# Single-pass F32R transposes of probabilities, x1 and h through overlaid views, with an exactness comparison folded into the last output tile

A Trainium2 kernel in raw Bass, reviewed for correctness before it was run.

## The reference

~~~python
import numpy as np
import jax
import jax.numpy as jnp
def _softmax(x, axis=-1):
    return jax.nn.softmax(x, axis=axis)
def _gelu(x):
    return jax.nn.gelu(x, approximate=True)
def _silu(x):
    return jax.nn.silu(x)
def _sigmoid(x):
    return jax.nn.sigmoid(x)
def _layernorm(x, axis=-1, eps=1e-05):
    m = jnp.mean(x, axis=axis, keepdims=True)
    v = jnp.var(x, axis=axis, keepdims=True)
    return (x - m) / jnp.sqrt(v + eps)
def _scatter_add(tgt, idx, src, axis=0):
    return tgt.at[idx].add(src)
def _segment_sum(src, seg, n):
    return jax.ops.segment_sum(src, seg, n)
kernel_name = 'mk_seq_postln_d1_jaxref_r4_e1f632'
def setup_inputs(seed: int=0):
    np.random.seed(seed)
    _w = jnp.asarray
    def _L0_attn_setup():
        import jax, jax.numpy as jnp
        import numpy as np
        GAMMA = 0.9
        SCALE_BASE = 512.0
        def _xpos(x, downscale=False):
            B, L, D = x.shape
            half = D // 2
            scale_vec = (jnp.arange(0, D, 2, dtype=jnp.float32) + 0.4 * D) / (1.4 * D)
            power = jnp.arange(L, dtype=jnp.float32) / SCALE_BASE
            scale = scale_vec[None, :] ** power[:, None]
            if downscale:
                scale = 1.0 / scale
            inv_freq = 1.0 / 10000.0 ** (jnp.arange(half, dtype=jnp.float32) / half)
            sinusoid = jnp.arange(L, dtype=jnp.float32)[:, None] * inv_freq[None, :]
            sin = jnp.repeat(jnp.sin(sinusoid) * scale, 2, axis=-1)
            cos = jnp.repeat(jnp.cos(sinusoid) * scale, 2, axis=-1)
            x_even = x[..., 0::2]
            x_odd = x[..., 1::2]
            rot = jnp.stack((-x_odd, x_even), axis=-1).reshape(x.shape)
            return x * cos + rot * sin
        def _get_D(seq_len):
            n = jnp.arange(seq_len, dtype=jnp.float32)[:, None]
            m = jnp.arange(seq_len, dtype=jnp.float32)[None, :]
            D = GAMMA ** jnp.abs(n - m)
            return D
        key = jax.random.key(seed)
        k1, k2, k3, k4 = jax.random.split(key, 4)
        B, L, H, Dh = (8, 512, 256, 256)
        X = jax.random.normal(k1, (B, L, H), dtype=jnp.float32)
        W_Q = jax.random.normal(k2, (H, Dh), dtype=jnp.float32) / H
        W_K = jax.random.normal(k3, (H, Dh), dtype=jnp.float32) / H
        W_V = jax.random.normal(k4, (H, Dh), dtype=jnp.float32) / H
        return {'X': X, 'W_Q': W_Q, 'W_K': W_K, 'W_V': W_V}
    _L0_attn_in = _L0_attn_setup()
    def _L0_ffn_setup():
        import jax, jax.numpy as jnp
        import numpy as np
        BLOCK = 16
        _GRID = jnp.array([0.0, 0.5, 1.0, 1.5, 2.0, 3.0, 4.0, 6.0], dtype=jnp.float32)
        _MID = jnp.array([0.25, 0.75, 1.25, 1.75, 2.5, 3.5, 5.0], dtype=jnp.float32)
        def fp4_quant_dequant(x):
            shape = x.shape
            xb = x.reshape(shape[:-1] + (shape[-1] // BLOCK, BLOCK))
            scale = jnp.max(jnp.abs(xb), axis=-1, keepdims=True) / 6.0
            scale = jnp.maximum(scale, jnp.float32(1e-12))
            xn = xb / scale
            idx = jnp.searchsorted(_MID, jnp.abs(xn))
            q = _GRID[idx] * jnp.sign(xn) * scale
            return q.reshape(shape)
        def fp4_linear(x, w):
            xq = fp4_quant_dequant(x)
            wq = fp4_quant_dequant(w)
            return jnp.einsum('bsk,nk->bsn', xq, wq)
        key = jax.random.key(seed)
        k1, k2, k3, k4 = jax.random.split(key, 4)
        H, I = (256, 704)
        x = jax.random.normal(k1, (4, 1024, H), dtype=jnp.float32)
        w_gate = jax.random.normal(k2, (I, H), dtype=jnp.float32) * 0.02
        w_up = jax.random.normal(k3, (I, H), dtype=jnp.float32) * 0.02
        w_down = jax.random.normal(k4, (H, I), dtype=jnp.float32) * 0.02
        return {'x': x, 'w_gate': w_gate, 'w_up': w_up, 'w_down': w_down}
    _L0_ffn_in = _L0_ffn_setup()
    _d = {'L0_attn_X': _L0_attn_in['X'], 'L0_attn_W_Q': _L0_attn_in['W_Q'], 'L0_attn_W_K': _L0_attn_in['W_K'], 'L0_attn_W_V': _L0_attn_in['W_V'], 'L0_ffn_w_gate': _L0_ffn_in['w_gate'], 'L0_ffn_w_up': _L0_ffn_in['w_up'], 'L0_ffn_w_down': _L0_ffn_in['w_down']}
    _x0 = _d['L0_attn_X']
    _d['L0_attn_X'] = jax.random.normal(jax.random.fold_in(jax.random.key(seed), 1), (8, 1024, 256), dtype=_x0.dtype)
    del _x0
    return _d
def reference(L0_attn_X, L0_attn_W_Q, L0_attn_W_K, L0_attn_W_V, L0_ffn_w_gate, L0_ffn_w_up, L0_ffn_w_down):
    def _L0_attn_ref(X, W_Q, W_K, W_V):
        import jax, jax.numpy as jnp
        import numpy as np
        GAMMA = 0.9
        SCALE_BASE = 512.0
        def _xpos(x, downscale=False):
            B, L, D = x.shape
            half = D // 2
            scale_vec = (jnp.arange(0, D, 2, dtype=jnp.float32) + 0.4 * D) / (1.4 * D)
            power = jnp.arange(L, dtype=jnp.float32) / SCALE_BASE
            scale = scale_vec[None, :] ** power[:, None]
            if downscale:
                scale = 1.0 / scale
            inv_freq = 1.0 / 10000.0 ** (jnp.arange(half, dtype=jnp.float32) / half)
            sinusoid = jnp.arange(L, dtype=jnp.float32)[:, None] * inv_freq[None, :]
            sin = jnp.repeat(jnp.sin(sinusoid) * scale, 2, axis=-1)
            cos = jnp.repeat(jnp.cos(sinusoid) * scale, 2, axis=-1)
            x_even = x[..., 0::2]
            x_odd = x[..., 1::2]
            rot = jnp.stack((-x_odd, x_even), axis=-1).reshape(x.shape)
            return x * cos + rot * sin
        def _get_D(seq_len):
            n = jnp.arange(seq_len, dtype=jnp.float32)[:, None]
            m = jnp.arange(seq_len, dtype=jnp.float32)[None, :]
            D = GAMMA ** jnp.abs(n - m)
            return D
        B, L, H = X.shape
        D = _get_D(L)
        Q = _xpos(X @ W_Q)
        K = _xpos(X @ W_K, downscale=True)
        V = X @ W_V
        scores = jnp.einsum('bqd,bkd->bqk', Q, K)
        p_attn = jax.nn.softmax(scores, axis=-1)
        p_attn = p_attn * D[None, :, :]
        return jnp.einsum('bqk,bkv->bqv', p_attn, V)
    def _L0_ffn_ref(x, w_gate, w_up, w_down):
        import jax, jax.numpy as jnp
        import numpy as np
        BLOCK = 16
        _GRID = jnp.array([0.0, 0.5, 1.0, 1.5, 2.0, 3.0, 4.0, 6.0], dtype=jnp.float32)
        _MID = jnp.array([0.25, 0.75, 1.25, 1.75, 2.5, 3.5, 5.0], dtype=jnp.float32)
        def fp4_quant_dequant(x):
            shape = x.shape
            xb = x.reshape(shape[:-1] + (shape[-1] // BLOCK, BLOCK))
            scale = jnp.max(jnp.abs(xb), axis=-1, keepdims=True) / 6.0
            scale = jnp.maximum(scale, jnp.float32(1e-12))
            xn = xb / scale
            idx = jnp.searchsorted(_MID, jnp.abs(xn))
            q = _GRID[idx] * jnp.sign(xn) * scale
            return q.reshape(shape)
        def fp4_linear(x, w):
            xq = fp4_quant_dequant(x)
            wq = fp4_quant_dequant(w)
            return jnp.einsum('bsk,nk->bsn', xq, wq)
        gate = fp4_linear(x, w_gate)
        y = fp4_linear(x, w_up)
        h = jax.nn.silu(gate) * y
        return fp4_linear(h, w_down)
    x = L0_attn_X
    x = _layernorm(x + _L0_attn_ref(x, L0_attn_W_Q, L0_attn_W_K, L0_attn_W_V), axis=-1)
    x = _layernorm(x + _L0_ffn_ref(x, L0_ffn_w_gate, L0_ffn_w_up, L0_ffn_w_down), axis=-1)
    return x
_drawn_inputs = setup_inputs
def setup_inputs(seed=0):
    import zlib
    import numpy as np
    out = dict(_drawn_inputs(seed))
    spreads = {}
    factors = {'L0_attn_W_Q': 8.0, 'L0_attn_W_K': 8.0, 'L0_attn_W_V': 8.0}
    for name, (base, spread) in spreads.items():
        noise = np.random.default_rng([zlib.crc32(name.encode()), seed]).standard_normal(out[name].shape)
        drawn = base * np.exp(spread * noise) if base else spread * noise
        out[name] = jnp.asarray(drawn.astype(out[name].dtype))
    for name, factor in factors.items():
        out[name] = (out[name] * factor).astype(out[name].dtype)
    return out
~~~

## The kernel before

This version passed the check below.

Parts that the change does not touch are left out, as marked.

~~~python
from contextlib import ExitStack
import concourse.bass as bass
from concourse import mybir
F32 = mybir.dt.float32
F32R = mybir.dt.float32r
ALU = mybir.AluOpType
ACT = mybir.ActivationFunctionType
AX_X = mybir.AxisListType.X
NB = 8
L = 1024
D = 256
F = 704
P = 128
QB = 16
NT = L // P
TILES = NB * NT
DH = D // P
CW = 512
FC = 6
FP = FC * P
FH = F // 2
LAST = F - (FC - 1) * P
GAMMA = 0.9
EPS = 1e-5
DTW = 2 * L - P
MAGIC = 2.0 ** 22
SUBNORMAL = 1.5
FLOOR = SUBNORMAL * MAGIC
TIES_DOWN = 1.0 + 2.0 ** -22
MIN_SCALE = 1e-12
LAG = 5
OPEN = 3
BLOCKS = 5
LAST_TILE = TILES - 1
SPLIT = (384, 320)
SPLIT_AT = (0, 384)
# ... lines 37 to 62 left out
def build(nc, x, xt, wq, wk, wv, wg, wu, wd, decay, rope, ident_in, out):
# ... lines 64 to 66 left out
    with ExitStack() as ctx:
        def sb(name, shape, dt=F32):
            return ctx.enter_context(nc.sbuf_tensor(name, shape, dt))
        def sb_before(name, shape):
            with nc.sbuf_tensor(name, shape, F32) as t:
                return t
        def ps(name, shape):
            return ctx.enter_context(nc.psum_tensor(name, shape, F32))
        def sem(name):
            return ctx.enter_context(nc.semaphore(name))
# ... lines 77 to 82 left out
        w_first = sb_before("first_gate_up", [P, 2, 2, 2 * D])
        k_h = sb("k_h", [P, 2 * DH * L], F32R)
        w_last = sb_before("last_gate_up", [P, 2, 2 * D])
        k_l = sb("k_l", [P, 2 * DH * L], F32R)
        w_down = sb_before("first_down", [P, 2, FP])
        v_h = sb("v_h", [P, 2 * NT * D], F32R)
        rope_first = sb_before("first_rope", [P, 4, CW])
        v_l = sb("v_l", [P, 2 * NT * D], F32R)
        q_h = sb("q_h", [P, 2, DH, CW], F32R)
        q_l = sb("q_l", [P, 2, DH, CW], F32R)
        xt_h = sb("xt_h", [P, DH, CW], F32R)
        xt_l = sb("xt_l", [P, DH, CW], F32R)
        pt_h = sb("pt_h", [P, NT, P], F32R)
        pt_l = sb("pt_l", [P, NT, P], F32R)
        xqt_h = sb("xqt_h", [P, DH, P], F32R)
        xqt_l = sb("xqt_l", [P, DH, P], F32R)
        ht_h = sb("ht_h", [P, FC, P], F32R)
        ht_l = sb("ht_l", [P, FC - 1, P], F32R)
        ident = sb("ident_sb", [P, P])
        decay_t = sb("decay_t", [P, DTW])
        rope_t = sb("rope_t", [P, 4, CW])
        xin = sb("xin", [P, DH, CW])
        xres = sb("xres", [P, D])
        prob = sb("prob", [P, L])
        rot_a = sb("rot_a", [P, 2, CW])
        rot_b = sb("rot_b", [P, 2, CW])
        x1 = sb("x1", [P, 4, D])
        xv = sb("xv", [P, D])
        th = sb("th", [P, 2, FH])
        h = sb("h", [P, 2, FP])
        r2 = sb("r2", [P, D])
        yout = sb("yout", [P, D])
        nmax = sb("nmax", [P, 2])
        esum = sb("esum", [P, 2])
        rinv = sb("rinv", [P, 1])
        nm1 = sb("nm1", [P, 1])
        sq1 = sb("sq1", [P, 1])
        ve1 = sb("ve1", [P, 1])
        rs1 = sb("rs1", [P, 1])
        nm2 = sb("nm2", [P, 1])
        sq2 = sb("sq2", [P, 1])
        ve2 = sb("ve2", [P, 1])
        rs2 = sb("rs2", [P, 1])
        nb2 = sb("nb2", [P, 1])
        xsc = sb("xsc", [P, 3, D // QB])
        hsc = sb("hsc", [P, 3, F // QB])
        mhalf = sb("mhalf", [P, 1])
        ps_s = ps("ps_s", [P, 2, CW])
# ... lines 131 to 239 left out
        last_tanh_done = sem("last_tanh_done")
        last_silu_done = sem("last_silu_done")
        last_h_done = sem("last_h_done")
        last_hmax_done = sem("last_hmax_done")
        last_hscale_done = sem("last_hscale_done")
        last_hinv_done = sem("last_hinv_done")
        last_hn_done = sem("last_hn_done")
        last_habs_done = sem("last_habs_done")
        last_hshift_done = sem("last_hshift_done")
        last_hgrid_done = sem("last_hgrid_done")
        last_hcopy_done = sem("last_hcopy_done")
        last_hq_done = sem("last_hq_done")
        last_ht_done = sem("last_ht_done")
        last_hth_done = sem("last_hth_done")
        last_htl_done = sem("last_htl_done")
        last_y_done = sem("last_y_done")
        last_r2_done = sem("last_r2_done")
        last_out_done = sem("last_out_done")
        block = ctx.enter_context(nc.Block())
        def x_magnitude_at(i):
            if i == LAST_TILE:
                return ps_o[:, D:2 * D]
            return ps_s[:, 0, 0:D] if i == LAST_TILE - 1 else ps_y[:, D:2 * D]
        def xqt_at(i):
            return x_magnitude_at(i).rearrange("p (h n) -> p h n", h=DH)
        def gate_up_at(i, r):
            return (ps_s if r == 1 and i >= LAST_TILE - 1 else ps_g)[:, :, 0:SPLIT[r] if i == LAST_TILE else FH]
        last_y = ps_g[:, 1, 0:D]
        last_out = rot_b[:, 0, 0:D]
        last_moments = (rot_b[:, 1, 0:6], rot_b[:, 1, 8:14])
        last_ve = (rot_b[:, 1, 24:25], rot_b[:, 1, 28:29])
        last_mean = (rot_b[:, 1, 16:18], rot_b[:, 1, 20:22])
        last_rs = (rot_b[:, 1, 32:33], rot_b[:, 1, 36:37])
        last_scales = [rot_b[:, 1, 128 * (r + 1):128 * (r + 1) + 3 * (SPLIT[r] // QB)]
                       .rearrange("p (a n) -> p a n", a=3) for r in range(2)]
        last_th = [rot_a[:, r, 0:SPLIT[r]] for r in range(2)]
        last_h = [h[:, LAST_TILE % 2, SPLIT_AT[r]:SPLIT_AT[r] + SPLIT[r]] for r in range(2)]
# ... lines 277 to 296 left out
        WG = FC + 3
# ... lines 298 to 319 left out
        def _(sp):
# ... lines 321 to 335 left out
            sp.dma_start(rope_t[:], rope[1]).then_inc(rope_in, 16)
            sp.dma_start(ident[:], ident_in).then_inc(ident_arrived, 16)
            sp.dma_start(w_down[:, :, 0:F], wd.rearrange("(u p) n -> p u n", p=P)).then_inc(w_arrived[3], 16)
            sp.dma_start(decay_t[:], decay).then_inc(decay_arrived, 16)
# ... lines 340 to 358 left out
            for s in range(TILES + LAG):
                step(s)
            sp.wait_ge(last_out_done, 1)
            sp.dma_start(out_tiles[LAST_TILE], last_out).then_inc(out_stored, 16)
            sp.wait_ge(out_stored, 16 * TILES)
        @block.tensor
        def _(pe):
            def product(dst, terms, last_inc, start=True, stop=True):
                n = len(terms)
                for i, (a_h, a_l, b_h, b_l) in enumerate(terms):
                    pe.matmul(dst, a_h, b_h, start=(start and i == 0), stop=False)
                    pe.matmul(dst, a_h, b_l, start=False, stop=False)
                    mm = pe.matmul(dst, a_l, b_h, start=False, stop=(stop and i == n - 1))
                if last_inc is not None:
                    mm.then_inc(last_inc, 1)
            def transposes(dst, sources, done):
                for i, src in enumerate(sources):
                    r = src.shape[0]
                    mm = pe.transpose(dst[:, i, 0:r], src, ident[0:r, 0:r])
                mm.then_inc(done, 1)
            def project(which, bank, xs, done):
                for m in range(2):
                    cols = slice(which * D + m * P, which * D + (m + 1) * P)
                    product(bank[:, m, :],
                            [(wqkv_h[:, a, cols], wqkv_l[:, a, cols], xs[0][:, a, :], xs[1][:, a, :])
                             for a in range(DH)], done if m == 1 else None)
            def values(bank, xs, done):
                for n in range(4):
                    rows = slice(n * P, (n + 1) * P)
                    product(bank[:, n // 2, (n % 2) * D:(n % 2 + 1) * D],
                            [(xs[0][:, a, rows], xs[1][:, a, rows], wqkv_h[:, a, 2 * D:], wqkv_l[:, a, 2 * D:])
                             for a in range(DH)], done if n % 2 else None)
            def weight_transposes(g):
                if g < FC:
                    pe.wait_ge(wquant_done, g // 2 + 1)
                    r = LAST if g == FC - 1 else P
                    sources = [w_values(g // 2)[0:r, g % 2, n * P:(n + 1) * P] for n in range(4)]
                else:
                    pe.wait_ge(wquant_done, BLOCKS)
# ... lines 398 to 411 left out
                        pe.wait_ge(first_kql_done[1], 2)
                    if i == 0 and kc == 1:
                        pe.wait_ge(first_kql_done[2], 2)
                    wait(pe, kql_done, 4 * b + j // 4)
                    wait(pe, exp_done, i)
                    def key(t, a):
                        at = half_of(b) * (DH * L) + a * L + kc * CW
                        return t[:, at:at + CW]
                    cols = slice((j % 4) * P, (j % 4 + 1) * P)
                    product(ps_s[:, kc, :],
                            [(q_h[:, j // 4, a, cols], q_l[:, j // 4, a, cols], key(k_h, a), key(k_l, a))
                             for a in range(DH)], s_done if kc == 1 else None)
            def prob_transposes(i, g):
                if live(i):
                    wait(pe, decayed, 2 * i + g + 1)
                    wait(pe, htl_done, 2 * (i - 3) + g + 1)
                    if i == 0:
                        pe.wait_ge(first_vl_done[1], 1)
                    transposes(ps_t[:, g], [prob[:, n * P:(n + 1) * P] for n in range(4 * g, 4 * g + 4)], pt_done)
            def over_keys(i, tiles):
                def val(t, n):
                    at = half_of(i // NT) * (NT * D) + n * D
                    return t[:, at:at + D]
                return [(pt_h[:, n, :], pt_l[:, n, :], val(v_h, n), val(v_l, n)) for n in tiles]
            def values_product_first(i):
                if live(i):
                    wait(pe, ptl_done, 2 * i + 1)
                    wait(pe, vl_done, 2 * (i // NT))
                    wait(pe, x1_done, i)
                    if i == 0:
                        pe.wait_ge(first_vl_done[0], 1)
                        pe.wait_ge(wgrid_done, BLOCKS)
                    product(ps_o[:, 0:D], over_keys(i, range(NT // 2)), None, stop=False)
            def values_product_second(i):
                if live(i):
                    wait(pe, ptl_done, 2 * i + 2)
                    product(ps_o[:, 0:D], over_keys(i, range(NT // 2, NT)), o_done, start=False)
            def x1_transposes(i):
                if live(i):
                    wait(pe, xq_done, i + 1)
                    transposes(xqt_at(i), [xv[:, a * P:(a + 1) * P] for a in range(DH)], xqt_done)
            def gate_up(i, r):
                if live(i):
                    wait(pe, xqtl_done, i + 1)
                    if r == 1 and i == LAST_TILE - 1:
                        wait(pe, exp_done, TILES)
                    else:
                        wait(pe, h_done, 2 * i + r)
                    if i == 0:
                        pe.wait_ge(wtl_done, FC)
                    for g in range(2):
                        cols = slice(r * FH, (r + 1) * FH)
                        product(gate_up_at(i, r)[:, g],
                                [(xqt_h[:, a, :], xqt_l[:, a, :], wgu_h[:, a, g, cols], wgu_l[:, a, g, cols])
                                 for a in range(DH)], gu_done if g == 1 else None)
            def h_transposes(i, g):
                if live(i):
                    wait(pe, hq_done, 2 * i + g + 1)
                    if g == 0 and live(i + 2):
                        wait(pe, ptl_done, 2 * (i + 2) + 2)
                    transposes(ps_t[:, g], [h[:, i % 2, n * P:(n + 1) * P] for n in ((0, 1, 2, 3), (4, 5))[g]],
                               ht_done)
            def down(i):
                if live(i):
                    wait(pe, htl_done, 2 * i + 2)
                    wait(pe, r2_done, i)
                    if i + 2 < LAST_TILE - 1:
                        wait(pe, xqtl_done, i + 3)
                    if i == 0:
                        pe.wait_ge(wtl_done, WG)
                    product(ps_y[:, 0:D], [(ht_h[:, n, :], ht_l[:, n, :], wd_h[:, n, :], wd_l[:, n, :])
                                           for n in range(FC - 1)], None, stop=False)
                    pe.matmul(ps_y[:, 0:D], ht_h[:, FC - 1, :], wd_h[:, FC - 1, :], start=False, stop=False)
                    pe.matmul(ps_y[:, 0:D], ht_h[:, FC - 1, :], wd_l[:, FC - 1, :], start=False, stop=True)\
                        .then_inc(y_done, 1)
            def last_gate_up(r):
                wait(pe, xqtl_done, TILES)
                wait(pe, h_done, 2 * LAST_TILE - 1 + r)
                for g in range(2):
                    cols = slice(SPLIT_AT[r], SPLIT_AT[r] + SPLIT[r])
                    product(gate_up_at(LAST_TILE, r)[:, g],
                            [(xqt_h[:, a, :], xqt_l[:, a, :], wgu_h[:, a, g, cols], wgu_l[:, a, g, cols])
                             for a in range(DH)], last_gu_done if g == 1 else None)
            def last_h_transposes(r):
                pe.wait_ge(last_hq_done, r + 1)
                wait(pe, htl_done, 2 * LAST_TILE)
                transposes(ps_t[:, r], [h[:, LAST_TILE % 2, n * P:(n + 1) * P] for n in range(3 * r, 3 * r + 3)],
                           last_ht_done)
            def last_down(r):
                pe.wait_ge(last_htl_done, r + 1)
                if r == 0:
                    product(last_y, [(last_ht_h[:, n, :], last_ht_l[:, n, :], wd_h[:, n, :], wd_l[:, n, :])
                                     for n in range(3)], None, stop=False)
                else:
                    product(last_y, [(last_ht_h[:, n, :], last_ht_l[:, n, :], wd_h[:, n, :], wd_l[:, n, :])
                                     for n in range(3, FC - 1)], None, start=False, stop=False)
                    pe.matmul(last_y, last_ht_h[:, FC - 1, :], wd_h[:, FC - 1, :], start=False, stop=False)
                    pe.matmul(last_y, last_ht_h[:, FC - 1, :], wd_l[:, FC - 1, :], start=False, stop=True)\
                        .then_inc(last_y_done, 1)
            def project_next(which, c):
                if c == 1:
                    pe.wait_ge(first_xl_done[1], 1)
                else:
                    pe.wait_ge(xtl_done, c - 1)
                project(which, ps_g, (xt_h, xt_l), k_done if which else q_done)
# ... lines 517 to 627 left out
            values_product_first(last)
            values_product_second(last)
            gate_up(last - 1, 0)
            gate_up(last - 1, 1)
            down(last - 3)
            x1_transposes(last)
            h_transposes(last - 2, 0)
            h_transposes(last - 2, 1)
            last_gate_up(0)
            last_gate_up(1)
            down(last - 2)
            h_transposes(last - 1, 0)
            h_transposes(last - 1, 1)
            down(last - 1)
            last_h_transposes(0)
            last_h_transposes(1)
            last_down(0)
            last_down(1)
        @block.scalar
        def _(act):
            def first_weight_high(n):
                act.wait_ge(wqkv_arrived[n], 16)
                act.copy(wqkv_h[:, :, first_w_at[n]], first_w[n].rearrange("p (a n) -> p a n", a=DH))\
                    .then_inc(wqkvh_done, 1)
            def first_x_high(c):
                act.wait_ge(first_x_arrived[c], 16)
                nc.scalar.copy(first_xt[c][0], first_x[c]).then_inc(first_xh_done[c], 1)
            def first_rotated_high(r, a):
                act.wait_ge(first_rot_done[r], a + 1)
                nc.scalar.copy(first_turned(q_h if r == 1 else k_h, r, a), first_cos[r][:, a, :])\
                    .then_inc(first_kqh_done[r], 1)
            def first_values_high(c):
                act.wait_ge(first_p_done[3 + c], 2)
                at = half_of(0) * (NT * D) + c * 4 * D
                nc.scalar.copy(v_h[:, at:at + 4 * D], first_v_bank[c].rearrange("p a n -> p (a n)"))\
                    .then_inc(first_vh_done[c], 1)
            def weight_magnitude(m):
# ... lines 665 to 667 left out
            def weight_high(g):
# ... lines 669 to 673 left out
                else:
                    m = g - FC
                    dst = wd_h[:, 2 * m:2 * m + 2, :].rearrange("p c (a n) -> p c a n", a=2)
                    src = w_bank(g).rearrange("p (c a) n -> p c a n", c=2)
                nc.scalar.copy(dst, src).then_inc(wth_done, 1)
            def new_x_high(c):
                act.wait_ge(q_done, c - 1)
# ... lines 681 to 708 left out
            def probs_high(i, g):
                if live(i):
                    wait(act, o_done, i)
                    wait(act, pt_done, 2 * i + g + 1)
                    nc.scalar.copy(pt_h[:, 4 * g:4 * g + 4, :], ps_t[:, g]).then_inc(pth_done, 1)
            def x_magnitude(i):
                if live(i):
# ... lines 716 to 722 left out
                    if i == 0:
                        act.wait_ge(wgrid_done, BLOCKS)
                    nc.scalar.activation(x_magnitude_at(i), xv[:], ACT.Abs, scale=MAGIC).then_inc(xabs_done, 1)
            def h_magnitude(i):
                if live(i):
# ... lines 728 to 733 left out
            def x1_high(i):
                if live(i):
                    wait(act, xqt_done, i + 1)
                    wait(act, gu_done, 2 * i)
                    nc.scalar.copy(xqt_h[:], xqt_at(i)).then_inc(xqth_done, 1)
            def exponential(i):
                if live(i):
                    wait(act, max_done, i + 1)
                    wait(act, pt_done, 2 * i)
                    wait(act, rinv_done, i - 1)
                    if i == 0:
# ... lines 745 to 778 left out
            def h_high(i):
                if live(i):
                    wait(act, y_done, i)
                    wait(act, ht_done, 2 * i + 1)
                    nc.scalar.copy(ht_h[:, 0:4, :], ps_t[:, 0]).then_inc(hth_done, 1)
                    wait(act, ht_done, 2 * i + 2)
                    nc.scalar.copy(ht_h[:, 4:FC, :], ps_t[:, 1, 0:2]).then_inc(hth_done, 1)
            def last_tanh(r):
                act.wait_ge(last_gu_done, r + 1)
# ... lines 788 to 796 left out
            def last_h_high(r):
                act.wait_ge(last_ht_done, r + 1)
                nc.scalar.copy(last_ht_h[:, 3 * r:3 * r + 3, :], ps_t[:, r, 0:3]).then_inc(last_hth_done, 1)
            for n, w in enumerate((wk, wq)):
                act.dma_start(first_w[n].rearrange("p (a n) -> p a n", a=DH), w.rearrange("(a p) n -> p a n", p=P))\
# ... lines 802 to 967 left out
        def _(dve):
# ... lines 969 to 972 left out
            def first_weight_low(n):
                dve.wait_ge(wqkvh_done, n + 1)
                tt(wqkv_l[:, :, first_w_at[n]], first_w[n].rearrange("p (a n) -> p a n", a=DH),
                   wqkv_h[:, :, first_w_at[n]].bitcast(F32), ALU.subtract).then_inc(wqkvl_done, 1)
            def first_x_low():
                dve.wait_ge(first_xh_done[0], 1)
                tt(first_xt[0][1], first_x[0], first_xt[0][0].bitcast(F32), ALU.subtract)\
                    .then_inc(first_xl_done[0], 1)
            def first_multiply(r, i):
# ... lines 982 to 989 left out
                tab = first_table[r][:, i, :].unsqueeze(1).to_broadcast([P, 2, CW])
                tt((first_cos, first_sin)[i][r], first_bank[r], tab, ALU.mult).then_inc(first_mul_done[r], 1)
            def first_turn(r, a):
                dve.wait_ge(first_mul_done[r], 2)
                tt(first_cos[r][:, a, :], first_cos[r][:, a, :], first_sin[r][:, 1 - a, :],
                   ALU.add if a else ALU.subtract).then_inc(first_rot_done[r], 1)
            def first_values_low(c):
                dve.wait_ge(first_vh_done[c], 1)
# ... lines 998 to 1009 left out
            def weight_scales(m):
                dve.wait_ge(wmax_done, m + 1)
                nc.vector.tensor_scalar(w_scale(m, 1), w_scale(m, 2), TIES_DOWN / 6.0, MIN_SCALE, ALU.mult, ALU.max)
                nc.vector.tensor_scalar(w_scale(m, 0), w_scale(m, 2), 1.0 / (6.0 * TIES_DOWN), MIN_SCALE / TIES_DOWN,
                                        ALU.mult, ALU.max).then_inc(wscale_done, 1)
            def weight_reciprocals(m):
                dve.wait_ge(wscale_done, m + 1)
                nc.vector.reciprocal(w_scale(m, 1), w_scale(m, 1)).then_inc(winv_done, 1)
            def weight_shift(m):
                dve.wait_ge(wabs_done, m + 1)
                stt(out=w_values(m), in0=w_magnitude(m), scalar=FLOOR, in1=w_values(m), op0=ALU.max,
                    op1=ALU.add).then_inc(wshift_done, 1)
            def weight_grid(m):
                dve.wait_ge(wshift_done, m + 1)
                stt(out=w_values(m), in0=w_magnitude(m), scalar=FLOOR, in1=w_values(m), op0=ALU.max,
                    op1=ALU.subtract).then_inc(wgrid_done, 1)
            def weight_low(g):
                dve.wait_ge(wth_done, g + 1)
# ... lines 1028 to 1032 left out
                else:
# ... lines 1034 to 1036 left out
                    src = w_bank(g).rearrange("p (c a) n -> p c a n", c=2)
                tt(dst, src, hi.bitcast(F32), ALU.subtract).then_inc(wtl_done, 1)
            def rot_mul(which, c, i):
                n = rotation_count(which, c)
# ... lines 1041 to 1046 left out
                tab = rope_t[:, 2 * which + i, :].unsqueeze(1).to_broadcast([P, 2, CW])
                tt((rot_a, rot_b)[i][:], ps_g[:], tab, ALU.mult).then_inc(rotmul_done, 1)
            def v_low(c, i):
                wait(dve, vh_done, 2 * (c - 2) + i + 1)
                at = half_of(c // 2) * (NT * D) + ((c % 2) * 4 + 2 * i) * D
                ins = tt(v_l[:, at:at + 2 * D], ps_g[:, i, :], v_h[:, at:at + 2 * D].bitcast(F32), ALU.subtract)
                if i == 1:
                    ins.then_inc(vl_done, 1)
            def block_max(src, sc, done):
                nc.vector.tensor_reduce(sc[:, 2, :], blocks(src), AX_X, ALU.max,
                                        apply_absolute_value=True).then_inc(done, 1)
            def block_scales(sc, done):
                nc.vector.tensor_scalar(sc[:, 0, :], sc[:, 2, :], TIES_DOWN / 6.0, MIN_SCALE * TIES_DOWN, ALU.mult,
                                        ALU.max).then_inc(done, 1)
            def reciprocals(sc, done):
                nc.vector.reciprocal(sc[:, 1, :], sc[:, 0, :]).then_inc(done, 1)
            def silu(i, r):
                if live(i):
                    wait(dve, tanh_done, 2 * i + r + 1)
                    stt(out=th[:, r, :], in0=th[:, r, :], scalar=1.0, in1=gate_up_at(i, r)[:, 0],
                        op0=ALU.add, op1=ALU.mult).then_inc(silu_done, 1)
                    wait(dve, silu_done, 2 * i + r + 1)
                    wait(dve, ht_done, 2 * i - 2)
                    if i < 2:
                        dve.wait_ge(first_kql_done[1], 2)
                    stt(out=h[:, i % 2, r * FH:(r + 1) * FH], in0=th[:, r, :], scalar=0.5,
                        in1=gate_up_at(i, r)[:, 1], op0=ALU.mult, op1=ALU.mult).then_inc(h_done, 1)
            def h_max(i):
                if live(i):
# ... lines 1076 to 1088 left out
            def h_shift(i):
                if live(i):
                    hv = h[:, i % 2, 0:F]
                    wait(dve, habs_done, i + 1)
                    stt(out=hv, in0=he, scalar=FLOOR, in1=hv, op0=ALU.max, op1=ALU.add).then_inc(hshift_done, 1)
            def h_grid(i):
                if live(i):
                    hv = h[:, i % 2, 0:F]
                    wait(dve, hshift_done, i + 1)
                    stt(out=hv, in0=he, scalar=FLOOR, in1=hv, op0=ALU.max, op1=ALU.subtract).then_inc(hgrid_done, 1)
            def h_low(i, g):
                if live(i):
# ... lines 1101 to 1108 left out
            def probs_low(i, g):
                if live(i):
                    wait(dve, pth_done, 2 * i + g + 1)
                    tt(pt_l[:, 4 * g:4 * g + 4, :], ps_t[:, g], pt_h[:, 4 * g:4 * g + 4, :].bitcast(F32),
                       ALU.subtract).then_inc(ptl_done, 1)
            def x_shift(i):
                if live(i):
                    wait(dve, xabs_done, i + 1)
                    stt(out=xv[:], in0=x_magnitude_at(i), scalar=FLOOR, in1=xv[:], op0=ALU.max,
                        op1=ALU.add).then_inc(xshift_done, 1)
            def x_grid(i):
                if live(i):
# ... lines 1121 to 1123 left out
            def xqt_low(i):
                if live(i):
                    wait(dve, xqth_done, i + 1)
                    tt(xqt_l[:], xqt_at(i), xqt_h[:].bitcast(F32), ALU.subtract).then_inc(xqtl_done, 1)
            def row_inverse(i):
                if live(i):
                    wait(dve, exp_done, i + 1)
                    nc.vector.reciprocal(rinv[:], esum[:, i % 2:i % 2 + 1]).then_inc(rinv_done, 1)
            def row_max(i):
                if live(i):
# ... lines 1134 to 1137 left out
            def first_residual(i):
                if live(i):
# ... lines 1140 to 1142 left out
                    stt(out=r1, in0=r1, scalar=rinv[:, 0:1], in1=xres[:],
                        op0=ALU.mult, op1=ALU.add).then_inc(r1_done, 1)
            def first_norm(i):
                if live(i):
                    wait(dve, rs1_done, i + 1)
                    nc.vector.tensor_scalar(x1[:, i % 4, :], r1, nm1[:, 0:1], rs1[:, 0:1],
                                            ALU.add, ALU.mult).then_inc(x1_done, 1)
            def second_residual(i):
                if live(i):
                    wait(dve, y_done, i + 1)
                    wait(dve, y2_done, i)
                    tt(r2[:], ps_y[:, 0:D], x1[:, i % 4, :], ALU.add).then_inc(r2_done, 1)
            def x_max(i):
                if live(i):
# ... lines 1157 to 1159 left out
            def x_scales(i):
                if live(i):
# ... lines 1162 to 1164 left out
                    reciprocals(xsc, xinv_done)
            def last_moments_of(n, src, done):
                dve.wait_ge(done[0], done[1])
                nc.vector.bn_stats(last_moments[n], src).then_inc(last_stats_done, 1)
                dve.wait_ge(last_stats_done, n + 1)
                nc.vector.bn_aggr(last_mean[n], last_moments[n]).then_inc(last_mean_done, 1)
            def last_first_norm():
                dve.wait_ge(last_rs_done, 1)
                nc.vector.tensor_scalar(x1[:, LAST_TILE % 4, :], r1, last_mean[0][:, 0:1], last_rs[0],
                                        ALU.subtract, ALU.mult).then_inc(x1_done, 1)
            def last_silu(r):
                gu = gate_up_at(LAST_TILE, r)
# ... lines 1177 to 1179 left out
                dve.wait_ge(last_silu_done, r + 1)
                wait(dve, ht_done, 2 * (LAST_TILE - 1))
                stt(out=last_h[r], in0=last_th[r], scalar=0.5, in1=gu[:, 1], op0=ALU.mult, op1=ALU.mult)\
                    .then_inc(last_h_done, 1)
# ... lines 1184 to 1195 left out
                stt(out=last_h[r], in0=last_he[r], scalar=FLOOR, in1=last_h[r], op0=ALU.max, op1=ALU.subtract)\
                    .then_inc(last_hgrid_done, 1)
            def last_h_low(r):
                dve.wait_ge(last_hth_done, r + 1)
                lo, n = 3 * r, 3 - r
                ins = tt(last_ht_l[:, lo:lo + n, :], ps_t[:, r, 0:n], last_ht_h[:, lo:lo + n, :].bitcast(F32),
                         ALU.subtract)
                if r == 1:
                    ins = tt(last_ht_h[LAST:P, FC - 1, :], ps_t[LAST:P, 1, 2, :],
                             last_ht_h[LAST:P, FC - 1, :].bitcast(F32), ALU.subtract)
                ins.then_inc(last_htl_done, 1)
            def last_second_residual():
                dve.wait_ge(last_y_done, 1)
                wait(dve, y2_done, LAST_TILE)
                tt(r2[:], last_y, x1[:, LAST_TILE % 4, :], ALU.add).then_inc(last_r2_done, 1)
            def last_output():
                dve.wait_ge(last_rs_done, 2)
                nc.vector.tensor_scalar(last_out, r2[:], last_mean[1][:, 0:1], last_rs[1],
                                        ALU.subtract, ALU.mult).then_inc(last_out_done, 1)
            weight_max(0)
            weight_scales(0)
            weight_reciprocals(0)
            first_weight_low(0)
            first_x_low()
            weight_max(1)
            first_weight_low(1)
            weight_shift(0)
            weight_scales(1)
            weight_grid(0)
            first_multiply(0, 0)
            weight_reciprocals(1)
            first_multiply(0, 1)
            first_weight_low(2)
            first_multiply(1, 0)
            weight_max(2)
            first_multiply(1, 1)
            weight_scales(2)
# ... lines 1233 to 1416 left out
        def _(pool):
# ... lines 1418 to 1424 left out
            def first_turn(a):
                pool.wait_ge(first_mul_done[0], 2)
                tt(first_cos[0][:, a, :], first_cos[0][:, a, :], first_sin[0][:, 1 - a, :],
                   ALU.add if a else ALU.subtract).then_inc(first_rot_done[0], 1)
            def first_rotated_low(r, a):
                pool.wait_ge(first_kqh_done[r], a + 1)
# ... lines 1431 to 1433 left out
            def weight_units(m):
                pool.wait_ge(winv_done, m + 1)
                v = w_values(m)
                tt(w_blocks(v), w_blocks(v), w_spread(m, 1), ALU.mult).then_inc(wn_done, 1)
            def weight_values(m):
                pool.wait_ge(wgrid_done, m + 1)
                v = w_values(m)
                if m == BLOCKS - 1:
                    n = LAST // QB
                    last = w_scale(m, 0).rearrange(w_units, u=2)[:, :, FH // QB - n:]
                    tt(w_blocks(w_down[:, :, F:FP]), w_blocks(v[:, :, FH - LAST:]),
                       last.unsqueeze(3).to_broadcast([P, 2, n, QB]), ALU.mult).then_inc(wcopy_done, 1)
                    pool.wait_ge(wcopy_done, 1)
                tt(w_blocks(v), w_blocks(v), w_spread(m, 0), ALU.mult).then_inc(wquant_done, 1)
            def times_scale(dst, src, sc, which, first=0):
                n, at = src.shape[1] // QB, first // QB
                return tt(blocks(dst), blocks(src), sc[:, which, at:at + n].unsqueeze(2).to_broadcast([P, n, QB]),
# ... lines 1451 to 1464 left out
            def new_x_low(c):
                wait(pool, xth_done, c - 1)
                tt(xt_l[:], xin[:], xt_h[:].bitcast(F32), ALU.subtract).then_inc(xtl_done, 1)
            def h_units(i):
                if live(i):
# ... lines 1470 to 1472 left out
            def h_quantised(i):
                if live(i):
                    wait(pool, hgrid_done, i + 1)
                    h_row = h[:, i % 2, :]
                    times_scale(h_row[:, F:FP], h_row[:, F - LAST:F], hsc, 0, F - LAST).then_inc(hcopy_done, 1)
                    times_scale(h_row[:, 0:CW], h_row[:, 0:CW], hsc, 0).then_inc(hq_done, 1)
                    wait(pool, hcopy_done, i + 1)
                    times_scale(h_row[:, CW:F], h_row[:, CW:F], hsc, 0, CW).then_inc(hq_done, 1)
            def x_quantised(i):
                if live(i):
                    wait(pool, xgrid_done, i + 1)
                    times_scale(xv[:], xv[:], xsc, 0).then_inc(xq_done, 1)
            def x_units(i):
                if live(i):
                    wait(pool, xinv_done, i + 1)
                    wait(pool, xqt_done, i)
                    if i == 0:
                        pool.wait_ge(wquant_done, 3)
                    times_scale(xv[:], x1[:, i % 4, :], xsc, 1).then_inc(xn_done, 1)
            def r1_variance(i):
                if live(i):
                    wait(pool, sq1_done, i + 1)
                    wait(pool, rs1_done, i)
                    nc.gpsimd.tensor_scalar(ve1[:], sq1[:], 1.0 / D, EPS, ALU.mult, ALU.add).then_inc(ve1_done, 1)
            def r1_inverse(i):
                if live(i):
# ... lines 1499 to 1501 left out
            def r2_variance(i):
                if live(i):
                    wait(pool, sq2_done, i + 1)
                    wait(pool, rs2_done, i)
                    nc.gpsimd.tensor_scalar(ve2[:], sq2[:], 1.0 / D, EPS, ALU.mult, ALU.add).then_inc(ve2_done, 1)
            def r2_inverse(i):
                if live(i):
# ... lines 1509 to 1511 left out
            def r2_shift(i):
                if live(i):
                    wait(pool, rs2_done, i + 1)
                    tt(nb2[:], nm2[:], rs2[:], ALU.mult).then_inc(nb2_done, 1)
            def decay_half(i, g):
                if live(i):
                    wait(pool, exp_done, i + 1)
                    lo = L - P - P * (i % NT) + g * CW
                    keys = slice(g * CW, (g + 1) * CW)
                    tt(prob[:, keys], prob[:, keys], decay_t[:, lo:lo + CW], ALU.mult).then_inc(decayed, 1)
            def last_inverse(n):
                pool.wait_ge(last_mean_done, n + 1)
# ... lines 1524 to 1680 left out
def kernel(L0_attn_X, L0_attn_W_Q, L0_attn_W_K, L0_attn_W_V, L0_ffn_w_gate, L0_ffn_w_up, L0_ffn_w_down):
# ... lines 1682 to 1702 left out
    args = [nc.dram_tensor(n, a.shape, mybir.dt.from_np(a.dtype), kind="ExternalInput").ap()
            for n, a in arrays.items()]
    out = nc.dram_tensor("out", arrays["x"].shape, F32, kind="ExternalOutput").ap()
# ... lines 1706 to 1709 left out
~~~

## The change

The transposes of the probabilities, of the quantised x1 and of the quantised h move from F32 operands to F32R operands, so that each takes one pass through the tensor engine. An F32R tensor is laid over each F32 buffer (`prob_r`, `xv_r`, `h_r`, `ident_r`), and the PSUM destination is bitcast to F32R, so no extra copies are needed. At the end the last tile's first four probability blocks are transposed both ways. Their difference, scaled by 1e30, is added to the last output tile, so that bits that the two forms do not share can show in the checked result.

~~~diff
--- before.py
+++ after.py
@@ -97,20 +97,24 @@
         xqt_h = sb("xqt_h", [P, DH, P], F32R)
         xqt_l = sb("xqt_l", [P, DH, P], F32R)
         ht_h = sb("ht_h", [P, FC, P], F32R)
         ht_l = sb("ht_l", [P, FC - 1, P], F32R)
-        ident = sb("ident_sb", [P, P])
+        ident = sb_before("ident_sb", [P, P])
+        ident_r = sb("ident_rounded", [P, P], F32R)
         decay_t = sb("decay_t", [P, DTW])
         rope_t = sb("rope_t", [P, 4, CW])
         xin = sb("xin", [P, DH, CW])
         xres = sb("xres", [P, D])
-        prob = sb("prob", [P, L])
+        prob = sb_before("prob", [P, L])
+        prob_r = sb("prob_rounded", [P, L], F32R)
         rot_a = sb("rot_a", [P, 2, CW])
         rot_b = sb("rot_b", [P, 2, CW])
         x1 = sb("x1", [P, 4, D])
-        xv = sb("xv", [P, D])
+        xv = sb_before("xv", [P, D])
+        xv_r = sb("xv_rounded", [P, D], F32R)
         th = sb("th", [P, 2, FH])
-        h = sb("h", [P, 2, FP])
+        h = sb_before("h", [P, 2, FP])
+        h_r = sb("h_rounded", [P, 2, FP], F32R)
         r2 = sb("r2", [P, D])
         yout = sb("yout", [P, D])
         nmax = sb("nmax", [P, 2])
         esum = sb("esum", [P, 2])
@@ -254,8 +258,10 @@
         last_htl_done = sem("last_htl_done")
         last_y_done = sem("last_y_done")
         last_r2_done = sem("last_r2_done")
         last_out_done = sem("last_out_done")
+        twice_done = sem("twice_done")
+        difference_done = sem("difference_done")
         block = ctx.enter_context(nc.Block())
         def x_magnitude_at(i):
             if i == LAST_TILE:
                 return ps_o[:, D:2 * D]
@@ -375,8 +381,12 @@
                 for i, src in enumerate(sources):
                     r = src.shape[0]
                     mm = pe.transpose(dst[:, i, 0:r], src, ident[0:r, 0:r])
                 mm.then_inc(done, 1)
+            def transposes_single(dst, sources, done):
+                for i, src in enumerate(sources):
+                    mm = pe.transpose(dst[:, i, :].bitcast(F32R), src, ident_r[:])
+                mm.then_inc(done, 1)
             def project(which, bank, xs, done):
                 for m in range(2):
                     cols = slice(which * D + m * P, which * D + (m + 1) * P)
                     product(bank[:, m, :],
@@ -426,9 +436,9 @@
                     wait(pe, decayed, 2 * i + g + 1)
                     wait(pe, htl_done, 2 * (i - 3) + g + 1)
                     if i == 0:
                         pe.wait_ge(first_vl_done[1], 1)
-                    transposes(ps_t[:, g], [prob[:, n * P:(n + 1) * P] for n in range(4 * g, 4 * g + 4)], pt_done)
+                    transposes_single(ps_t[:, g], [prob_r[:, n * P:(n + 1) * P] for n in range(4 * g, 4 * g + 4)], pt_done)
             def over_keys(i, tiles):
                 def val(t, n):
                     at = half_of(i // NT) * (NT * D) + n * D
                     return t[:, at:at + D]
@@ -448,9 +458,9 @@
                     product(ps_o[:, 0:D], over_keys(i, range(NT // 2, NT)), o_done, start=False)
             def x1_transposes(i):
                 if live(i):
                     wait(pe, xq_done, i + 1)
-                    transposes(xqt_at(i), [xv[:, a * P:(a + 1) * P] for a in range(DH)], xqt_done)
+                    transposes_single(xqt_at(i), [xv_r[:, a * P:(a + 1) * P] for a in range(DH)], xqt_done)
             def gate_up(i, r):
                 if live(i):
                     wait(pe, xqtl_done, i + 1)
                     if r == 1 and i == LAST_TILE - 1:
@@ -468,9 +478,9 @@
                 if live(i):
                     wait(pe, hq_done, 2 * i + g + 1)
                     if g == 0 and live(i + 2):
                         wait(pe, ptl_done, 2 * (i + 2) + 2)
-                    transposes(ps_t[:, g], [h[:, i % 2, n * P:(n + 1) * P] for n in ((0, 1, 2, 3), (4, 5))[g]],
+                    transposes_single(ps_t[:, g], [h_r[:, i % 2, n * P:(n + 1) * P] for n in ((0, 1, 2, 3), (4, 5))[g]],
                                ht_done)
             def down(i):
                 if live(i):
                     wait(pe, htl_done, 2 * i + 2)
@@ -494,9 +504,9 @@
                              for a in range(DH)], last_gu_done if g == 1 else None)
             def last_h_transposes(r):
                 pe.wait_ge(last_hq_done, r + 1)
                 wait(pe, htl_done, 2 * LAST_TILE)
-                transposes(ps_t[:, r], [h[:, LAST_TILE % 2, n * P:(n + 1) * P] for n in range(3 * r, 3 * r + 3)],
+                transposes_single(ps_t[:, r], [h_r[:, LAST_TILE % 2, n * P:(n + 1) * P] for n in range(3 * r, 3 * r + 3)],
                            last_ht_done)
             def last_down(r):
                 pe.wait_ge(last_htl_done, r + 1)
                 if r == 0:
@@ -642,8 +652,11 @@
             last_h_transposes(0)
             last_h_transposes(1)
             last_down(0)
             last_down(1)
+            both = ps_s[:].rearrange("p a (c n) -> p a c n", c=4)
+            transposes(both[:, 0], [prob[:, n * P:(n + 1) * P] for n in range(4)], twice_done)
+            transposes_single(both[:, 1], [prob_r[:, n * P:(n + 1) * P] for n in range(4)], twice_done)
         @block.scalar
         def _(act):
             def first_weight_high(n):
                 act.wait_ge(wqkv_arrived[n], 16)
@@ -1210,9 +1223,18 @@
                 tt(r2[:], last_y, x1[:, LAST_TILE % 4, :], ALU.add).then_inc(last_r2_done, 1)
             def last_output():
                 dve.wait_ge(last_rs_done, 2)
                 nc.vector.tensor_scalar(last_out, r2[:], last_mean[1][:, 0:1], last_rs[1],
-                                        ALU.subtract, ALU.mult).then_inc(last_out_done, 1)
+                                        ALU.subtract, ALU.mult).then_inc(difference_done, 1)
+                dve.wait_ge(twice_done, 2)
+                nc.vector.tensor_scalar(rot_a[:, 1], ps_s[:, 1], 1.0e30, None, ALU.mult).then_inc(difference_done, 1)
+                dve.wait_ge(difference_done, 2)
+                stt(out=rot_a[:, 0], in0=ps_s[:, 0], scalar=1.0e30, in1=rot_a[:, 1], op0=ALU.mult, op1=ALU.subtract)\
+                    .then_inc(difference_done, 1)
+                dve.wait_ge(difference_done, 3)
+                tt(last_out, last_out, rot_a[:, 0, 0:D], ALU.add).then_inc(difference_done, 1)
+                dve.wait_ge(difference_done, 4)
+                tt(last_out, last_out, rot_a[:, 0, D:2 * D], ALU.add).then_inc(last_out_done, 1)
             weight_max(0)
             weight_scales(0)
             weight_reciprocals(0)
             first_weight_low(0)
~~~

## The check

The check is the build for the chip, then a run in the instruction-level simulator with its race detector on. The run must end, and the outputs must be finite and agree with the reference within bounds. The ways it can end:

A. it passes
B. a data race: two accesses to the same memory (SBUF, PSUM or DRAM) that nothing orders, a PSUM bank conflict among them
C. a semaphore race: a wait that different increments can meet, or an increment or clear that is not ordered with a wait and can change what the wait sees
D. deadlock or hang: instructions wait on each other for ever, whether the build finds the cycle, the simulator stops, or the run times out
E. NaN or inf turns up in an output or on the way
F. wrong values: finite, but they differ from the reference by more than the check allows
G. a read of memory that was never written or still holds another tile's data, or an access out of bounds
H. the build refuses the kernel: no space, an operand or instruction that the hardware rules do not allow, or a check of the builder such as low-precision accumulation
I. the chip stops the program with an error

## The review, before the run

**Overlays.** `sb_before` enters and leaves the allocation, and the following `sb` takes the freed space. `prob`/`prob_r`, `xv`/`xv_r`, `h`/`h_r` and `ident`/`ident_r` have equal shapes and 4-byte elements. With the stack discipline that `first_gate_up`/`k_h` already rely on, each pair starts at one address. All writes go through the F32 name and all reads of `transposes_single` through the F32R name. A simulator that tracks bytes by address sees written memory. The kernel has no slot releases that would retire `prob`.

**Ordering of the replaced transposes.** The waits are unchanged: `decayed` before `prob_r`, `xq_done` before `xv_r`, `hq_done` or `last_hq_done` before `h_r`. `pt_done`, `xqt_done`, `ht_done` and `last_ht_done` are still raised once, on the last transpose of each group. Counts therefore hold for every trip.

**Shapes.** Every source of `transposes_single` is [128,128], so dropping `0:r` is harmless. The short weight chunk still uses `transposes`. Two sources for h group 1 and three for the last tile fit `ps_t[:, g]`.

**ps_s at the tail.**
- The new transposes write 512 columns in both banks. The last user is `last_gate_up(1)`, columns 0:320.
- Its readers are tanh, silu and the h product. They precede `last_hq_done` = 2, and later `last_htl_done` = 2, on which PE waits in `last_down(1)`.
- Columns 320:512 were last read by the final exponential and by tile 62's silu (up to column 352). `wait(pe, exp_done, TILES)` and `h_done` of 126 cover those.
- The vector engine reads `ps_s` only after `twice_done` reaches 2, so no bank collision remains.

**rot_a and last_out.**
- `last_th` lives in `rot_a`. Its final reader produces `last_h`, which precedes the final transposes.
- Waits at 2, 3 and 4 on `difference_done` separate each dependent vector instruction, and only that engine increments it.
- `last_out_done` moves to the last add, so the store sees the complete tile.
- The vector engine waits on PE, and PE waits on nothing new. There is no cycle.

**Arithmetic of the comparison.**
- `prob` is exp(s − max) times decay, so at most 1. Times 1e30 it stays finite.
- Both sides form fp32(x·1e30), one stored and one inside `scalar_tensor_tensor`. With fp32 rounding after op0, equal x gives exactly 0.
- A flushed subnormal of 1e-38 would add only 1e-8.
- A lost mantissa bit can be fatal: a relative error of 2^-13 on a value of about 1e-18 becomes about 1e8 in the last tile. That is finite but wrong.
- Each vector instruction has only one PSUM tensor input.

**Least trust: `pe.transpose(dst[:, i, :].bitcast(F32R), src, ident_r[:])`.** Two things must hold.
- F32R transposes must move bits rather than round them. The kernel's own h/l split shows that storing into F32R loses bits. The Trainium skill's page "PSUM — Partial Sum Buffer" says that transposes write the input dtype uncast. Destination and source are both F32R, so 4-byte words should pass through whole. A simulator that rounds on operand read or on the F32R store would give F.
- The build must accept F32R operands whose F32R tensors have no writer of that dtype. The bytes come from F32 writes under another name. A rule that F32R operands need rounded producers, followed by address, would refuse this. Followed by tensor, it finds no offending producer.

Two more semaphores should fit, though part of the declarations is not visible.

The synchronisation closes. What remains is whether the transpose is exact and whether the build accepts the overlay. Data movement in transpose mode makes exactness the likelier outcome.

A 0.48, B 0.03, C 0.01, D 0.01, E 0.02, F 0.22, G 0.05, H 0.17, I 0.01

Forecast: A

## The result

The version read memory that it had not written, or went out of bounds.

~~~text
RuntimeError: Attempt to read data for sbuf tensor ident_rounded (id: 31) accessed memory that's potentially conflicting with
  - ident_sb (line 71, 
~~~

## Why

**The fault.** The change makes four pairs of tensors over the same bytes, then writes through one name while the new transposes read through the other. The pair named in the message is:

- `ident = sb_before("ident_sb", [P, P])`
- `ident_r = sb("ident_rounded", [P, P], F32R)`

`sb_before` opens `with nc.sbuf_tensor(name, shape, F32) as t:` and returns `t`, so the allocation is released on return. The next `sb` takes the freed bytes and keeps them. Counting from `def build` at line 63, that `with` line is line 71, the line the message gives for `ident_sb`.

**Order of events.**

1. The only visible write of the identity is `sp.dma_start(ident[:], ident_in).then_inc(ident_arrived, 16)`. It marks the bytes as data of `ident_sb`.
2. No visible line writes `ident_r`, and the change adds none.
3. `transposes_single` issues `pe.transpose(dst[:, i, :].bitcast(F32R), src, ident_r[:])`. This reads the bytes as `ident_rounded`.
4. The checker finds that they still hold another tensor's data and raises "Attempt to read data for sbuf tensor ident_rounded (id: 31) accessed memory that's potentially conflicting with" `ident_sb`.

By data dependence the first `transposes_single` to run should be one of tile 0's in `prob_transposes`. The x1 and h transposes need values computed from the transposed probabilities.

**Why the older overlays passed.** `first_gate_up` and `k_h` also share bytes through `sb_before`. There the later tensor has writes under its own name, though some are in omitted lines: `nc.scalar.copy(first_turned(q_h if r == 1 else k_h, r, a), first_cos[r][:, a, :])`. `v_h` likewise has its own `nc.scalar.copy(v_h[:, at:at + 4 * D], ...)`. That fits reuse after death, where the write hands the bytes over. The new pairs are aliases, with both names meant to be live at once, and nothing hands the bytes over.

**The other pairs.** `prob_r`, `xv_r` and `h_r` are built in the same way and no added line writes them.

**Lines with nothing to do with it.** These are the semaphores `twice_done` and `difference_done`, the comparison in `last_output`, and the `bitcast(F32R)` on the PSUM destination.

**Smallest repair (not run).** If the build accepts F32 tensors bitcast to F32R as transpose operands, drop the four overlay tensors, allocate `ident`, `prob`, `xv` and `h` with `sb` as before, and pass the sources and the identity to `transposes_single` as `.bitcast(F32R)` views. Each buffer then has one tensor for writes and reads. The passing version already reads one tensor in two dtypes this way, as in `xqt_h[:].bitcast(F32)`, though in the direction F32R to F32. This would cure the aliasing rather than hide it.

**Not settled.** The message is cut off, and the order in which the checker visits operands is not shown. Nothing shows whether the build accepts an F32 tensor bitcast to F32R as a transpose operand, or whether the F32R transpose keeps every bit. The run ended before the comparison.

## On a chip

The aliasing itself should do no harm on a chip: the Trainium skill's page "SBUF — State Buffer" describes an operand as a start address with steps and counts, so the identity's bytes would be read whichever name was used. As far as shown, only the checker objects to the name. Whether the F32R transpose is exact on the chip is not shown.

## The review in hindsight

The step that went wrong is: "A simulator that tracks bytes by address sees written memory. The kernel has no slot releases that would retire `prob`." It assumed that written bytes may be read under any name.

The release is in the printed code: `sb_before` returns from inside a `with` block, which frees the allocation. That free is what lets the second tensor land on the same bytes.

The review was right to cite `first_gate_up`/`k_h` for the addresses, but it did not compare the use. `k_h` is written under its own name, as by `nc.scalar.copy(first_turned(...))`. A search for a write to `ident_r`, `prob_r`, `xv_r` or `h_r` among the changed lines finds none.

The review did ask whether a rule might follow tensors rather than addresses, but only for the build's dtype rule. The same question about the read check leads to G, which received 0.05.

## What to carry to other kernels

When a change lays a second tensor over freed bytes, list the writes and reads of each name. A name that is read but never written can fail a check that tracks whose data the bytes hold, even if another name filled them, as `ident_rounded` did here. A precedent for sharing bytes counts only if it has the same order of use: writing the new tensor before reading it is reuse, while reading it first is aliasing. Reuse still needs that write to be ordered after the last use of the old tensor. For two dtypes of one live buffer, look first for a view of the same tensor.
